# A change to a kernel

A Trainium2 kernel in Tile for eight cores. Each change is traced through the code before it is run; then its result is given, and at the end why.

## The inputs

From the reference program:

~~~python
kernel_name = 'mk_decoder_postln_d1_seqx_r8_ff77a2'
~~~

The reference program's inputs, by name, type and shape, before any split over the cores:

~~~text
x: bfloat16 [128, 64, 128]
ctx_1024: bfloat16 [128, 64, 128]
L0_attn_W_in: bfloat16 [384, 128]
L0_attn_W_out: bfloat16 [128, 128]
L0_attn_ln_g: bfloat16 [128]
L0_attn_ln_b: bfloat16 [128]
L0_xattn_ln1_g: bfloat16 [128]
L0_xattn_ln1_b: bfloat16 [128]
L0_xattn_ln2_g: bfloat16 [128]
L0_xattn_ln2_b: bfloat16 [128]
L0_xattn_Wq: bfloat16 [128, 1024]
L0_xattn_Wkv: bfloat16 [128, 2048]
L0_xattn_Wo: bfloat16 [1024, 128]
L0_ffn_W1: bfloat16 [8, 128, 512]
L0_ffn_b1: bfloat16 [8, 512]
L0_ffn_W2: bfloat16 [8, 512, 128]
L0_ffn_b2: bfloat16 [8, 128]
L0_ffn_Wg: bfloat16 [128, 8]
L0_ffn_bg: bfloat16 [8]
~~~

## The kernel

This version passes the check below.

~~~python
import numpy as np
import ml_dtypes
from concourse import mybir
FP = mybir.dt.float32
BF = mybir.dt.bfloat16
AF = mybir.ActivationFunctionType
ALU = mybir.AluOpType
AX = mybir.AxisListType
LAG = 6
NT = 8
EPS = 1e-5
TRUE_MAX = False
V_ON_DVE = (3,)
BLOCKS = [(0, 4), (4, 4)]
def input_shard_spec():
    ax = ("core_a", "core_b", "hbm")
    return {"x": (ax, None, None), "ctx_1024": (ax, None, None)}
def kernel(tc, ins, outs):
    with tc.nc.allow_low_precision(reason="bf16 matmul operands"):
        _body(tc, ins, outs)
def _tables():
    inv = 1.0 / 10000.0 ** (np.arange(0, 64, 2, dtype=np.float32) / 64)
    fr = np.arange(64, dtype=np.float32)[:, None] * inv[None, :]
    fr = np.repeat(fr, 2, axis=-1)
    sg = np.tile(np.array([-1.0, 1.0], np.float32), 32)
    cs = np.concatenate([np.cos(fr), np.sin(fr) * sg], axis=1)
    cs = np.concatenate([cs, cs], axis=0)
    blk = np.kron(np.eye(2), np.ones((64, 64)))
    eye = np.eye(128)
    return np.concatenate([eye, 2 * eye, blk, cs], axis=1).astype(ml_dtypes.bfloat16)
def _sel():
    s = np.zeros((16, 16, 128), np.float32)
    for j in range(16):
        s[j, j, :] = 1.0
    return s.reshape(16, 2048).astype(ml_dtypes.bfloat16)
def _body(tc, ins, outs):
    nc = tc.nc
    V, S, G, T = nc.vector, nc.scalar, nc.gpsimd, nc.tensor
    tab_d = nc.inline_tensor(_tables(), name="tab_const")
    sel_d = nc.inline_tensor(_sel(), name="sel_const")
    with (
        tc.sbuf_pool(name="const", bufs=1) as cp,
        tc.sbuf_pool(name="w2", bufs=2) as wp,
        tc.sbuf_pool(name="w3", bufs=3) as wp3,
        tc.sbuf_pool(name="w6", bufs=6) as wp6,
        tc.psum_pool(name="pb", bufs=4) as pb,
        tc.psum_pool(name="pm", bufs=4) as pm,
    ):
        xv = ins["x"].rearrange("b s d -> (b s) d").rearrange("(t p) d -> p t d", p=128)
        cv = ins["ctx_1024"].rearrange("b s d -> (b s) d").rearrange("(t p) d -> p t d", p=128)
        X = cp.tile([128, NT, 128], BF, name="X")
        C = cp.tile([128, NT, 128], BF, name="C")
        tab = cp.tile([128, 512], BF, name="tab")
        win = cp.tile([128, 3, 128], BF, name="win")
        vecA = cp.tile([2, 128], BF, name="vecA")
        vecB = cp.tile([4, 128], BF, name="vecB")
        wq = cp.tile([128, 1024], BF, name="wq")
        wkv = cp.tile([128, 2048], BF, name="wkv")
        wout = cp.tile([128, 128], BF, name="wout")
        for i, n in enumerate(["L0_attn_ln_g", "L0_attn_ln_b"]):
            nc.scalar.dma_start(out=vecA[i:i + 1, :], in_=ins[n][:].unsqueeze(0))
        nc.sync.dma_start(out=X[:, 0:2, :], in_=xv[:, 0:2, :])
        nc.sync.dma_start(out=tab[:], in_=tab_d[:, :])
        nc.sync.dma_start(out=win[:], in_=ins["L0_attn_W_in"].rearrange("(c p) d -> p c d", p=128))
        nc.sync.dma_start(out=X[:, 2:4, :], in_=xv[:, 2:4, :])
        nc.sync.dma_start(out=C[:, 0:2, :], in_=cv[:, 0:2, :])
        nc.sync.dma_start(out=wq[:], in_=ins["L0_xattn_Wq"][:, :])
        nc.sync.dma_start(out=wkv[:], in_=ins["L0_xattn_Wkv"][:, :])
        for i, n in enumerate(["L0_xattn_ln1_g", "L0_xattn_ln1_b", "L0_xattn_ln2_g", "L0_xattn_ln2_b"]):
            nc.scalar.dma_start(out=vecB[i:i + 1, :], in_=ins[n][:].unsqueeze(0))
        nc.sync.dma_start(out=wout[:], in_=ins["L0_attn_W_out"][:, :])
        nc.sync.dma_start(out=C[:, 2:4, :], in_=cv[:, 2:4, :])
        nc.sync.dma_start(out=X[:, 4:8, :], in_=xv[:, 4:8, :])
        nc.sync.dma_start(out=C[:, 4:8, :], in_=cv[:, 4:8, :])
        wo = cp.tile([128, 8, 128], BF, name="wo")
        nc.sync.dma_start(out=wo[:], in_=ins["L0_xattn_Wo"].rearrange("(p c) d -> p c d", c=8))
        if TRUE_MAX:
            sel = cp.tile([16, 16, 128], BF, name="sel")
            nc.sync.dma_start(out=sel[:].rearrange("p a b -> p (a b)"), in_=sel_d[:, :])
        wg = cp.tile([128, 8], BF, name="wg")
        nc.sync.dma_start(out=wg[:], in_=ins["L0_ffn_Wg"][:, :])
        bg = cp.tile([1, 8], BF, name="bg")
        nc.sync.dma_start(out=bg[:], in_=ins["L0_ffn_bg"][:].unsqueeze(0))
        b2 = cp.tile([8, 128], BF, name="b2")
        nc.sync.dma_start(out=b2[:], in_=ins["L0_ffn_b2"][:, :])
        b1r = cp.tile([8, 512], BF, name="b1r")
        nc.sync.dma_start(out=b1r[:], in_=ins["L0_ffn_b1"][:, :])
        w1 = cp.tile([128, 8, 512], BF, name="w1")
        nc.sync.dma_start(out=w1[:], in_=ins["L0_ffn_W1"].rearrange("e d f -> d e f"))
        w2 = cp.tile([128, 8, 4, 128], BF, name="w2")
        nc.sync.dma_start(out=w2[:], in_=ins["L0_ffn_W2"].rearrange("e (p c) d -> p e c d", c=4))
        idn, idn2, blk = tab[:, 0:128], tab[:, 128:256], tab[:, 256:384]
        cos, sin = tab[:, 384:448], tab[:, 448:512]
        nh = cp.tile([128, 16], FP, name="nh")
        V.memset(nh[:], -0.5)
        ones = cp.tile([128, 128], BF, name="ones")
        V.memset(ones[:], 1.0)
        NV = 8
        Vt = cp.tile([128, NV, 16, 66], BF, name="Vt")
        V.memset(Vt[:, :, :, 64:66], 1.0)
        X2T = cp.tile([128, NT * 128], BF, name="X2T")
        warm = cp.tile([128, 1], FP, name="warm")
        S.activation(warm[:], nh[:, 0:1], AF.Exp)
        def rstd(out, var, n, eps=EPS):
            ve = wp6.tile([128, 16], FP, name="ve")
            V.tensor_scalar(ve[:, 0:n], var, scalar1=eps, scalar2=None, op0=ALU.add)
            G.tensor_tensor(out, ve[:, 0:n], nh[:, 0:n], op=ALU.pow)
        col = cp.tile([128, 6], FP, name="col")
        winT = cp.tile([128, 384], BF, name="winT")
        woutT = cp.tile([128, 128], BF, name="woutT")
        KVT = cp.tile([128, 16, 128], BF, name="KVT")
        X1 = cp.tile([128, NT, 128], BF, name="X1")
        Mt = cp.tile([128, 16, 128], BF, name="Mt")
        def stats(src, n):
            mv = wp6.tile([128, 4, 2], FP, name="mv")
            for i in range(n):
                st = wp6.tile([128, 6], FP, name="st")
                V.bn_stats(st[:], src(i))
                V.bn_aggr(mv[:, i, :], st[:])
            return mv
        def lnapply(eng, out, src, mean, rs):
            eng.tensor_scalar(out, src, scalar1=mean, scalar2=rs, op0=ALU.subtract, op1=ALU.mult)
        def vec_cols(v, i0, n):
            pv = pm.tile([128, 8], BF, name="m")
            T.transpose(pv[:, 0:n], v[:], idn[0:n, 0:n])
            V.tensor_copy(col[:, i0:i0 + n], pv[:, 0:n])
        def win_prep():
            pw = pm.tile([128, 512], BF, name="m")
            for c in range(3):
                T.transpose(pw[:, c * 128:(c + 1) * 128], win[:, c, :], idn)
            V.tensor_copy(winT[:], pw[:, 0:384])
        def wout_prep():
            pw2 = pm.tile([128, 128], BF, name="m")
            T.transpose(pw2[:], wout[:], idn)
            S.copy(woutT[:], pw2[:])
        ops = []
        def at(when, fn):
            ops.append((when, len(ops), fn))
        class Rec:
            pass
        def stage1(g, T0):
            t0 = 2 * g
            r = Rec()
            first = g < 2
            def s_x():
                r.mv = stats(lambda i: X[:, t0 + i, :], 2)
                r.rs = wp.tile([128, 2], FP, name="rsx")
                rstd(r.rs[:], r.mv[:, 0:2, 1], 2)
            def s_c():
                r.mc = stats(lambda i: C[:, t0 + i, :], 2)
                r.rc = wp.tile([128, 2], FP, name="rsc")
                rstd(r.rc[:], r.mc[:, 0:2, 1], 2)
            def s_zx():
                r.z = wp.tile([128, 2, 128], BF, name="zx")
                for i in range(2):
                    lnapply(V if first else G, r.z[:, i, :], X[:, t0 + i, :], r.mv[:, i, 0:1], r.rs[:, i:i + 1])
            def s_zc():
                r.zc = wp.tile([128, 2, 128], BF, name="zc")
                for i in range(2):
                    lnapply(V if g == 0 else G, r.zc[:, i, :], C[:, t0 + i, :], r.mc[:, i, 0:1], r.rc[:, i:i + 1])
            def s_xt():
                p = pm.tile([128, 2, 128], BF, name="m")
                for i in range(2):
                    T.transpose(p[:, i, :], r.z[:, i, :], idn)
                r.xnT = wp.tile([128, 2, 128], BF, name="xnT")
                S.activation(r.xnT[:], p[:], AF.Identity, scale=col[:, 0:1], bias=col[:, 1:2])
                r.qkv = wp.tile([128, 2, 384], BF, name="qkv")
                r.ss = wp.tile([128, 2, 2], FP, name="ss")
                r.rn = wp.tile([128, 2, 2], FP, name="rn")
            def s_ct():
                pc = pm.tile([128, 2, 128], BF, name="m")
                for i in range(2):
                    T.transpose(pc[:, i, :], r.zc[:, i, :], idn)
                S.activation(KVT[:, 2 * t0:2 * t0 + 4, 0:64], pc[:].rearrange("p t (b k) -> p (t b) k", b=2), AF.Identity, scale=col[:, 2:3], bias=col[:, 3:4])
            def s_qkv(i):
                pq = pb.tile([128, 512], FP, name="b")
                T.matmul(pq[:, 0:384], lhsT=r.xnT[:, i, :], rhs=winT[:], start=True, stop=True)
                S.copy(r.qkv[:, i, :], pq[:, 0:384])
            def s_ss(i):
                for j in range(2):
                    sq = wp.tile([128, 128], BF, name="sq")
                    hv = r.qkv[:, i, j * 128:(j + 1) * 128]
                    V.tensor_tensor_reduce(out=sq[:], in0=hv, in1=hv, op0=ALU.mult, op1=ALU.add, scale=1.0, scalar=1e-6, accum_out=r.ss[:, i, j:j + 1])
            def s_rn():
                G.tensor_tensor(r.rn[:].rearrange("p a b -> p (a b)"), r.ss[:].rearrange("p a b -> p (a b)"), nh[:, 0:4], op=ALU.pow)
            def s_rot():
                qk4 = r.qkv[:, :, 0:256].rearrange("p t (q r) -> p t q r", q=2)[:, :, :, 0:64]
                t2 = wp.tile([128, 2, 2, 64], BF, name="t2")
                E = V
                sn2 = sin.rearrange("p (i two) -> p i two", two=2)
                src = qk4.rearrange("p t q (i two) -> p t q i two", two=2)
                dst = t2[:].rearrange("p t q (i two) -> p t q i two", two=2)
                for o in range(2):
                    E.tensor_tensor(dst[:, :, :, :, o], src[:, :, :, :, 1 - o], sn2[:, :, o].unsqueeze(1).unsqueeze(1).to_broadcast([128, 2, 2, 32]), op=ALU.mult)
                E.tensor_tensor(qk4, qk4, cos.unsqueeze(1).unsqueeze(1).to_broadcast([128, 2, 2, 64]), op=ALU.mult)
                E.tensor_tensor(qk4, qk4, t2[:], op=ALU.add)
            def s_kv():
                r.kvp = wp.tile([128, 2, 128], BF, name="kvp")
                for i in range(2):
                    V.scalar_tensor_tensor(r.kvp[:, i, :], in0=r.qkv[:, i, 128:256], scalar=r.rn[:, i, 1:2], in1=r.qkv[:, i, 256:384], op0=ALU.mult, op1=ALU.mult)
            def s_pa():
                r.pa = pm.tile([128, 2, 128], FP, name="m")
                T.matmul(r.pa[:].rearrange("p a b -> p (a b)"), lhsT=blk, rhs=r.kvp[:].rearrange("p a b -> p (a b)"), start=True, stop=True)
                r.y = wp.tile([128, 2, 128], BF, name="y")
                for i in range(2):
                    V.scalar_tensor_tensor(r.y[:, i, :], in0=r.qkv[:, i, 0:128], scalar=r.rn[:, i, 0:1], in1=r.pa[:, i, :], op0=ALU.mult, op1=ALU.mult)
            def s_yt():
                py = pm.tile([128, 2, 128], BF, name="m")
                for i in range(2):
                    T.transpose(py[:, i, :], r.y[:, i, :], idn)
                r.yT = wp.tile([128, 2, 128], BF, name="yT")
                S.copy(r.yT[:], py[:])
            def s_u():
                r.pu = pm.tile([128, 2, 128], FP, name="m")
                for i in range(2):
                    T.matmul(r.pu[:, i, :], lhsT=r.yT[:, i, :], rhs=woutT[:], start=True, stop=False)
                    T.matmul(r.pu[:, i, :], lhsT=idn2, rhs=X[:, t0 + i, :], start=False, stop=True)
                r.mu = stats(lambda i: r.pu[:, i, :], 2)
                ve2 = wp.tile([128, 2, 2], FP, name="ve2")
                V.tensor_scalar(ve2[:, 0, :], r.mu[:, 0:2, 1], scalar1=EPS, scalar2=None, op0=ALU.add)
                V.tensor_scalar(ve2[:, 1, :], r.mu[:, 0:2, 1], scalar1=1.0 + EPS, scalar2=EPS * EPS, op0=ALU.mult, op1=ALU.add)
                r.rs2 = wp.tile([128, 2, 2], FP, name="rs2")
                r.cc = wp.tile([128, 2], FP, name="cc")
                G.tensor_tensor(r.rs2[:].rearrange("p a b -> p (a b)"), ve2[:].rearrange("p a b -> p (a b)"), nh[:, 0:4], op=ALU.pow)
                G.tensor_tensor(r.cc[:], r.rs2[:, 0, :], r.rs2[:, 1, :], op=ALU.mult)
                G.tensor_tensor(r.cc[:], r.cc[:], ve2[:, 1, :], op=ALU.mult)
            def s_zl():
                r.zl = wp.tile([128, 2, 128], BF, name="zl")
                for i in range(2):
                    lnapply(V, r.zl[:, i, :], r.pu[:, i, :], r.mu[:, i, 0:1], r.rs2[:, 1, i:i + 1])
            def s_lt():
                pl = pm.tile([128, 2, 128], BF, name="m")
                for i in range(2):
                    T.transpose(pl[:, i, :], r.zl[:, i, :], idn)
                S.activation(KVT[:, 2 * t0:2 * t0 + 4, 64:128], pl[:].rearrange("p t (b k) -> p (t b) k", b=2), AF.Identity, scale=col[:, 4:5], bias=col[:, 5:6])
            def s_x1():
                for i in range(2):
                    G.tensor_scalar(X1[:, t0 + i, :], r.zl[:, i, :], scalar1=r.cc[:, i:i + 1], scalar2=None, op0=ALU.mult)
            if g == 0:
                T0 = 0
                plan = [(-20, s_x), (-18, s_zx), (-16, s_xt), (-15.8, s_c), (-15, lambda: s_qkv(0)), (-14.5, lambda: s_qkv(1)),
                        (-13.8, lambda: s_ss(0)), (-13, lambda: s_ss(1)), (-12.8, s_rn), (-12.7, s_rot), (-12.6, s_zc), (-10, s_kv), (-9, s_pa),
                        (-8.9, s_ct), (-7.5, s_yt), (-6, s_u), (-5.5, s_zl), (-5, s_lt), (2.5, s_x1)]
            elif g == 1:
                T0 = 0
                plan = [(-15.9, s_x), (-14, s_zx), (-13, s_xt), (-10.3, lambda: s_qkv(0)), (-9.8, lambda: s_qkv(1)),
                        (-5.95, lambda: s_ss(0)), (-5.94, lambda: s_ss(1)), (-5.9, s_rn), (-5.3, s_rot), (-4.5, s_kv), (-4.4, s_c), (-4.3, s_zc),
                        (0.5, s_pa), (1.5, s_yt), (2.2, s_ct), (2.5, s_u), (4, s_zl), (5, s_lt), (5.5, s_x1)]
            else:
                plan = [(0, s_x), (1.5, s_zx), (1.9, s_c), (4, s_xt), (4.2, s_zc), (5, lambda: s_qkv(0)), (6, lambda: s_qkv(1)),
                        (6.9, lambda: s_ss(0)), (7.4, lambda: s_ss(1)), (7.45, s_rn), (8.2, s_rot), (7.3, s_ct), (9.2, s_kv), (10, s_pa),
                        (11.5, s_yt), (13, s_u), (15, s_zl), (16, s_lt), (16.5, s_x1)]
            for (dt, fn) in plan:
                at(T0 + dt + 0.05, fn)
        qT = cp.tile([128, 8, 128], BF, name="qT")
        kT = cp.tile([128, 8, 128], BF, name="kT")
        def wm_t(src, dst, half):
            p = pm.tile([128, 4, 128], BF, name="m")
            for c in range(4):
                cc = 4 * half + c
                T.transpose(p[:, c, :], src[:, cc * 128:(cc + 1) * 128], idn)
            S.copy(dst[:, 4 * half:4 * half + 4, :], p[:])
        def wm_m(half):
            mv = Mt[:].rearrange("p (c two) d -> p c two d", two=2)
            pe = pb.tile([128, 4, 128], FP, name="b")
            pd = pb.tile([128, 4, 128], FP, name="b")
            for k in range(4):
                c = 4 * half + k
                T.matmul(pe[:, k, :], lhsT=qT[0:64, c, :], rhs=kT[0:64, c, :], start=True, stop=True)
                T.matmul(pd[:, k, :], lhsT=qT[64:128, c, :], rhs=kT[64:128, c, :], start=True, stop=True)
            S.copy(mv[:, 4 * half:4 * half + 4, 0, :], pe[:])
            S.copy(mv[:, 4 * half:4 * half + 4, 1, :], pd[:])
        X2 = cp.tile([128, NT, 128], BF, name="X2")
        gates = cp.tile([128, NT, 8], FP, name="gates")
        acc = cp.tile([128, NT, 128], FP, name="acc")
        tiles = {}
        def a_init(t):
            st = Rec()
            st.QK = wp3.tile([128, 2, 16, 64], BF, name="QK")
            if TRUE_MAX:
                st.mx = wp3.tile([128, 16], FP, name="mx")
            tiles[t] = st
        def a_qk(t, i):
            st = tiles[t]
            lT = KVT[:, 2 * t:2 * t + 2, 64:128]
            p = pb.tile([128, 4, 128], FP, name="b")
            for h in range(4):
                T.matmul(p[:, h, :], lhsT=Mt[:, i * 4 + h, :], rhs=lT, start=True, stop=True)
            S.copy(st.QK[:, :, i * 4:i * 4 + 4, :].rearrange("p b h q -> p h b q"), p[:].rearrange("p h (b q) -> p h b q", b=2))
        def a_v(t, i):
            b, n = i // 2, i % 2
            vs = (2 * t + b) % NV
            p = pb.tile([128, 512], FP, name="b")
            T.matmul(p[:], lhsT=KVT[:, 2 * t + b, :], rhs=wkv[:, 1024 + n * 512:1024 + (n + 1) * 512], start=True, stop=True)
            dst = Vt[:, vs, 8 * n:8 * n + 8, 0:64]
            src = p[:].rearrange("p (h d) -> p h d", h=8)
            if i in V_ON_DVE:
                V.tensor_copy(dst, src)
            else:
                S.copy(dst, src)
        def a_max(t, i):
            st = tiles[t]
            p = pb.tile([128, 4, 128], FP, name="b")
            for b in range(2):
                for k in range(2):
                    T.matmul(p[:, b * 2 + k, :], lhsT=st.QK[:, b, 4 * i + 2 * k:4 * i + 2 * k + 2, :], rhs=KVT[:, 2 * t + b, :], start=True, stop=True)
            V.reduce_max(st.mx[:, 4 * i:4 * i + 4], p[:], axis=AX.X)
        def a_maxT(t):
            st = tiles[t]
            nm = wp.tile([128, 16], BF, name="nm")
            V.tensor_scalar(nm[:], st.mx[:], scalar1=-1.0, scalar2=None, op0=ALU.mult)
            p = pm.tile([16, 128], BF, name="m")
            T.transpose(p[:], nm[:], idn)
            st.mT = wp3.tile([16, 128], BF, name="mT")
            V.tensor_copy(st.mT[:], p[:])
        def b_s(t, i):
            st = tiles[t]
            if i == 0:
                st.PT = wp.tile([128, 4, 2, 4, 64], BF, name="PT")
                st.On = wp.tile([128, 16, 64], BF, name="On")
            p = pb.tile([128, 2, 4, 64], FP, name="b")
            for b in range(2):
                T.matmul(p[:, b], lhsT=KVT[:, 2 * t + b, :], rhs=st.QK[:, b, 4 * i:4 * i + 4, :], start=True, stop=not TRUE_MAX)
                if TRUE_MAX:
                    for k in range(2):
                        T.matmul(p[:, b, 2 * k:2 * k + 2, :], lhsT=sel[:, i * 4 + b * 2 + k, :], rhs=st.mT[:], start=False, stop=(k == 1))
            S.activation(st.PT[:, i].rearrange("p b h q -> p (b h q)"), p[:].rearrange("p b h q -> p (b h q)"), AF.Exp, scale=0.125)
        def b_o(t, i):
            st = tiles[t]
            p = pm.tile([128, 4, 66], FP, name="m")
            for h in range(4):
                for b in range(2):
                    T.matmul(p[64 * b:64 * b + 64, h, 0:65], lhsT=st.PT[:, i, b, h, :], rhs=Vt[:, (2 * t + b) % NV, 4 * i + h, 0:65], start=True, stop=True)
            r = wp.tile([128, 4], FP, name="r")
            V.reciprocal(r[:], p[:, :, 64])
            V.tensor_tensor(st.On[:, 4 * i:4 * i + 4, :], p[:, :, 0:64], r[:].unsqueeze(2).to_broadcast([128, 4, 64]), op=ALU.mult)
        def c_piece(t, i):
            st = tiles[t]
            if i == 0:
                pt = pm.tile([128, 8, 128], BF, name="m")
                Of = st.On[:].rearrange("p h d -> p (h d)").rearrange("p (j c) -> p c j", c=8)
                for c in range(8):
                    T.transpose(pt[:, c, :], Of[:, c, :], idn)
                st.OT = wp.tile([128, 8, 128], BF, name="OT")
                V.tensor_copy(st.OT[:], pt[:])
            elif i == 1:
                st.pu = pm.tile([128, 128], FP, name="m")
                for c in range(8):
                    T.matmul(st.pu[:], lhsT=st.OT[:, c, :], rhs=wo[:, c, :], start=(c == 0), stop=False)
                T.matmul(st.pu[:], lhsT=idn, rhs=X1[:, t, :], start=False, stop=True)
                st.mv = stats(lambda _: st.pu[:], 1)
                st.rs = wp.tile([128, 1], FP, name="rso")
                rstd(st.rs[:], st.mv[:, 0, 1:2], 1)
            elif i == 2:
                lnapply(V, X2[:, t, :], st.pu[:], st.mv[:, 0, 0:1], st.rs[:])
            else:
                p2 = pm.tile([128, 128], BF, name="m")
                T.transpose(p2[:], X2[:, t, :], idn)
                V.tensor_copy(X2T[:, t * 128:(t + 1) * 128], p2[:])
        def toks(blkno, w):
            t0, nb = BLOCKS[blkno]
            return X2T[:, t0 * 128:(t0 + nb) * 128].rearrange("p (j w) -> p w j", w=nb)[:, w, :]
        rts = {}
        def r_logits(bi):
            t0, nb = BLOCKS[bi]
            rt = rts[bi] = Rec()
            pg = pm.tile([128, 4, 8], FP, name="m")
            for w in range(nb):
                T.matmul(pg[:, w, :], lhsT=toks(bi, w), rhs=wg[:], start=True, stop=False)
                T.matmul(pg[:, w, :], lhsT=ones[0:1, :], rhs=bg[:], start=False, stop=True)
            lg = rt.lg = wp.tile([128, 4, 8], FP, name="lg")
            V.tensor_copy(lg[:, 0:nb, :], pg[:, 0:nb, :])
            m8 = rt.m8 = wp.tile([128, 4, 8], FP, name="m8")
            for w in range(nb):
                V.max(out=m8[:, w, :], in_=lg[:, w, :])
            df = wp.tile([128, 4], FP, name="df")
            V.tensor_tensor(df[:, 0:nb], m8[:, 0:nb, 0], m8[:, 0:nb, 1], op=ALU.subtract)
            th = rt.th = wp.tile([128, 4], FP, name="th")
            S.activation(th[:, 0:nb], df[:, 0:nb], AF.Tanh, scale=0.5)
        def r_gates(bi):
            t0, nb = BLOCKS[bi]
            rt = rts[bi]
            lg, m8, th = rt.lg, rt.m8, rt.th
            g2 = wp.tile([128, 4], FP, name="g2")
            V.tensor_scalar(g2[:, 0:nb], th[:, 0:nb], scalar1=-0.5, scalar2=0.5, op0=ALU.mult, op1=ALU.add)
            eq = wp.tile([128, 4, 8], FP, name="eq")
            ge = wp.tile([128, 4, 8], FP, name="ge")
            def bc(ap):
                return ap.unsqueeze(2).to_broadcast([128, nb, 8])
            V.tensor_tensor(eq[:, 0:nb], lg[:, 0:nb], bc(m8[:, 0:nb, 0]), op=ALU.is_equal)
            V.tensor_tensor(ge[:, 0:nb], lg[:, 0:nb], bc(m8[:, 0:nb, 1]), op=ALU.is_ge)
            V.tensor_tensor(eq[:, 0:nb], eq[:, 0:nb], bc(th[:, 0:nb]), op=ALU.mult)
            V.tensor_tensor(eq[:, 0:nb], eq[:, 0:nb], bc(g2[:, 0:nb]), op=ALU.add)
            V.tensor_tensor(gates[:, t0:t0 + nb, :], eq[:, 0:nb], ge[:, 0:nb], op=ALU.mult)
            gb = rt.gb = wp.tile([128, 4, 8], BF, name="gb")
            V.tensor_copy(gb[:, 0:nb], gates[:, t0:t0 + nb, :])
        def r_gt(bi):
            t0, nb = BLOCKS[bi]
            rt = rts[bi]
            gb = rt.gb
            pgt = pm.tile([8, 4, 128], BF, name="m")
            for w in range(nb):
                T.transpose(pgt[:, w, :], gb[:, w, :], idn)
            gT = rt.gT = wp.tile([8, 4, 128], BF, name="gT")
            V.tensor_copy(gT[:, 0:nb], pgt[:, 0:nb])
        def r_acc(bi):
            t0, nb = BLOCKS[bi]
            gT = rts[bi].gT
            pz = pm.tile([128, 4, 128], FP, name="m")
            for w in range(nb):
                T.matmul(pz[:, w, :], lhsT=gT[:, w, :], rhs=b2[:], start=True, stop=False)
                T.matmul(pz[:, w, :], lhsT=toks(bi, w), rhs=idn, start=False, stop=True)
            V.tensor_copy(acc[:, t0:t0 + nb, :], pz[:, 0:nb])
        hs = {}
        def f_h(bi, e, c):
            t0, nb = BLOCKS[bi]
            n = nb * 128
            if c == 0:
                hs[bi, e] = wp3.tile([128, 4, 512], BF, name="hT")
            w1e = w1[:, e, :].rearrange("p (j c) -> p c j", c=4)
            p = pb.tile([128, 512], FP, name="b")
            T.matmul(p[:, 0:n], lhsT=w1e[:, c, :], rhs=X2T[:, t0 * 128:t0 * 128 + n], start=True, stop=True)
            S.activation(hs[bi, e][:, c, 0:n], p[:, 0:n], AF.Gelu, bias=b1c[:, c, e:e + 1])
        def f_y(bi, e, w):
            t0, nb = BLOCKS[bi]
            n = nb * 128
            py = pm.tile([128, 1, 128], FP, name="m")
            hv = hs[bi, e][:, :, 0:n].rearrange("p c (j w) -> p c w j", w=nb)
            for c in range(4):
                T.matmul(py[:, 0, :], lhsT=hv[:, c, w, :], rhs=w2[:, e, c, :], start=(c == 0), stop=(c == 3))
            t = t0 + w
            V.scalar_tensor_tensor(acc[:, t, :], in0=py[:, 0, :], scalar=gates[:, t, e:e + 1], in1=acc[:, t, :], op0=ALU.mult, op1=ALU.add)
        of = outs[0].rearrange("(r b) s d -> r (b s) d", r=8)
        fin = {}
        def f_stat(t):
            fin[t] = stats(lambda i: acc[:, t, :], 1)
        def f_norm(bi, w0, n):
            t0, nb = BLOCKS[bi]
            rs = wp3.tile([128, 4], FP, name="rsf")
            ve = wp6.tile([128, 16], FP, name="ve")
            for i in range(n):
                V.tensor_scalar(ve[:, i:i + 1], fin[t0 + w0 + i][:, 0, 1:2], scalar1=EPS, scalar2=None, op0=ALU.add)
            G.tensor_tensor(rs[:, 0:n], ve[:, 0:n], nh[:, 0:n], op=ALU.pow)
            X3 = cp.tile([128, n, 128], BF, name=f"X3_{bi}_{w0}")
            for i in range(n):
                t = t0 + w0 + i
                lnapply(V, X3[:, i, :], acc[:, t, :], fin[t][:, 0, 0:1], rs[:, i:i + 1])
            every = cp.tile([128, 8, n, 128], BF, name=f"every{bi}_{w0}")
            with tc.collective(replica_groups=[list(range(8))], shared_outs=[every[:]], sems=1) as cc:
                (recv,) = cc.sems
                inc = cc.remote_dma_broadcast_einops(every[:], X3[:], remote_sem=recv, repeat="R p t f -> S p R t f")
                cc.wait_inc(recv, inc, acquire=[every[:]])
            dst = of[:, t0 * 128:(t0 + nb) * 128, :].rearrange("r (p w) d -> p r w d", w=nb)[:, :, w0:w0 + n, :].rearrange("p r w d -> p r (w d)")
            nc.sync.dma_start(out=dst, in_=every[:].rearrange("p r w d -> p r (w d)"))
        b1c = cp.tile([128, 4, 8], FP, name="b1c")
        def bias1():
            p = pm.tile([128, 4, 8], BF, name="m")
            b1v = b1r[:].rearrange("e (p c) -> e c p", c=4)
            for c in range(4):
                T.transpose(p[:, c, :], b1v[:, c, :], idn[0:8, 0:8])
            V.tensor_copy(b1c[:], p[:])
        ET = mybir.EngineType
        LB = 2 if TRUE_MAX else 1
        at(-19.9, win_prep)
        at(-17.5, lambda: vec_cols(vecA, 0, 2))
        at(-12.5, lambda: wm_t(wq, qT, 0))
        at(-11.5, lambda: wm_t(wq, qT, 1))
        at(-10.5, wout_prep)
        at(-9.5, lambda: wm_t(wkv, kT, 0))
        at(-8.5, lambda: wm_t(wkv, kT, 1))
        at(-12.65, lambda: vec_cols(vecB, 2, 4))
        at(-6.5, lambda: wm_m(0))
        at(-5.5, lambda: wm_m(1))
        for g in range(4):
            stage1(g, (0, 0, -0.5, 7)[g])
        for t in range(NT):
            at(4 * t - 0.01, lambda t=t: a_init(t))
            for i in range(4):
                n = 4 * t + i
                at(n + 0.2, lambda t=t, i=i: a_qk(t, i))
                at(n + 0.6, lambda t=t, i=i: a_v(t, i))
                if TRUE_MAX:
                    at(n + 1.5, lambda t=t, i=i: a_max(t, i))
                m = n + 4 * LB
                at(m + 0.4, lambda t=t, i=i: b_s(t, i))
                at(m + 2.1, lambda t=t, i=i: b_o(t, i))
            if TRUE_MAX:
                at(4 * t + 6, lambda t=t: a_maxT(t))
            m = 4 * (t + LB)
            at(m + 6.7, lambda t=t: c_piece(t, 0))
            at(m + 8.7, lambda t=t: c_piece(t, 1))
            at(m + 10.7, lambda t=t: c_piece(t, 2))
            at(m + 11.7, lambda t=t: c_piece(t, 3))
        at(20.8, bias1)
        n = 4 * (NT + LB) - 0.05
        for bi, m in ((0, 4 * (4 + LB) + 9.4), (1, n + 11.4)):
            for d, fn in ((0, r_logits), (1, r_gates), (2.2, r_gt), (3.2, r_acc)):
                at(m + d * 0.8, lambda fn=fn, bi=bi: fn(bi))
        for bi, (t0, nb) in enumerate(BLOCKS):
            dt = 0.13 * nb
            for e in range(8):
                for c in range(4):
                    at(n, lambda bi=bi, e=e, c=c: f_h(bi, e, c))
                    if c < nb:
                        at(n + LAG * dt + 0.01, lambda bi=bi, e=e, c=c: f_y(bi, e, c))
                    n += dt
            m = n + (LAG - 4) * dt
            for w0 in range(0, nb, 2):
                at(m + (w0 + 1) * dt + 0.015, lambda bi=bi, w0=w0: (f_stat(BLOCKS[bi][0] + w0), f_stat(BLOCKS[bi][0] + w0 + 1)))
                at(m + (w0 + 1) * dt + 0.016, lambda bi=bi, w0=w0: f_norm(bi, w0, 2))
        ops.sort(key=lambda o: (o[0], o[1]))
        with tc.manual_schedule(engines={ET.PE, ET.Activation, ET.DVE, ET.Pool}):
            for (_, _, fn) in ops:
                fn()
~~~

## The check

Each version is built for the chip and then run in the instruction-level simulator with its race detector on. The run must end, and the outputs must be finite and agree with the reference within bounds. A version can fail by a data race, a semaphore race, a deadlock, NaN or inf, wrong values, a read of memory that it has not written, or a refusal by the build. The simulator fills memory that was never written with NaN and refuses most reads of bytes that still belong to an earlier tile. Tile gives a tile its slot at its first write; tiles of one tag take their slots in the order in which the code first writes them, while other ready work may be reordered; a deadlock over slots is found when the kernel is built.

## Change 1, to the kernel above

~~~diff
--- before.py
+++ after.py
@@ -7,6 +7,7 @@
 ALU = mybir.AluOpType
 AX = mybir.AxisListType
 LAG = 6
+M1 = 99
 NT = 8
 EPS = 1e-5
 TRUE_MAX = False
@@ -57,18 +58,18 @@
         wq = cp.tile([128, 1024], BF, name="wq")
         wkv = cp.tile([128, 2048], BF, name="wkv")
         wout = cp.tile([128, 128], BF, name="wout")
-        for i, n in enumerate(["L0_attn_ln_g", "L0_attn_ln_b"]):
-            nc.scalar.dma_start(out=vecA[i:i + 1, :], in_=ins[n][:].unsqueeze(0))
         nc.sync.dma_start(out=X[:, 0:2, :], in_=xv[:, 0:2, :])
         nc.sync.dma_start(out=tab[:], in_=tab_d[:, :])
         nc.sync.dma_start(out=win[:], in_=ins["L0_attn_W_in"].rearrange("(c p) d -> p c d", p=128))
+        for i, n in enumerate(["L0_attn_ln_g", "L0_attn_ln_b"]):
+            nc.sync.dma_start(out=vecA[i:i + 1, :], in_=ins[n][:].unsqueeze(0))
         nc.sync.dma_start(out=X[:, 2:4, :], in_=xv[:, 2:4, :])
         nc.sync.dma_start(out=C[:, 0:2, :], in_=cv[:, 0:2, :])
         nc.sync.dma_start(out=wq[:], in_=ins["L0_xattn_Wq"][:, :])
         nc.sync.dma_start(out=wkv[:], in_=ins["L0_xattn_Wkv"][:, :])
+        nc.sync.dma_start(out=wout[:], in_=ins["L0_attn_W_out"][:, :])
         for i, n in enumerate(["L0_xattn_ln1_g", "L0_xattn_ln1_b", "L0_xattn_ln2_g", "L0_xattn_ln2_b"]):
-            nc.scalar.dma_start(out=vecB[i:i + 1, :], in_=ins[n][:].unsqueeze(0))
-        nc.sync.dma_start(out=wout[:], in_=ins["L0_attn_W_out"][:, :])
+            nc.sync.dma_start(out=vecB[i:i + 1, :], in_=ins[n][:].unsqueeze(0))
         nc.sync.dma_start(out=C[:, 2:4, :], in_=cv[:, 2:4, :])
         nc.sync.dma_start(out=X[:, 4:8, :], in_=xv[:, 4:8, :])
         nc.sync.dma_start(out=C[:, 4:8, :], in_=cv[:, 4:8, :])
@@ -134,6 +135,8 @@
             T.transpose(pw2[:], wout[:], idn)
             S.copy(woutT[:], pw2[:])
         ops = []
+        def us(x):
+            return (x - 22.4) / 1.5
         def at(when, fn):
             ops.append((when, len(ops), fn))
         class Rec:
@@ -153,7 +156,7 @@
             def s_zx():
                 r.z = wp.tile([128, 2, 128], BF, name="zx")
                 for i in range(2):
-                    lnapply(V if first else G, r.z[:, i, :], X[:, t0 + i, :], r.mv[:, i, 0:1], r.rs[:, i:i + 1])
+                    lnapply(V if g < 2 else G, r.z[:, i, :], X[:, t0 + i, :], r.mv[:, i, 0:1], r.rs[:, i:i + 1])
             def s_zc():
                 r.zc = wp.tile([128, 2, 128], BF, name="zc")
                 for i in range(2):
@@ -180,9 +183,10 @@
                 for j in range(2):
                     sq = wp.tile([128, 128], BF, name="sq")
                     hv = r.qkv[:, i, j * 128:(j + 1) * 128]
-                    V.tensor_tensor_reduce(out=sq[:], in0=hv, in1=hv, op0=ALU.mult, op1=ALU.add, scale=1.0, scalar=1e-6, accum_out=r.ss[:, i, j:j + 1])
+                    V.tensor_tensor_reduce(out=sq[:], in0=hv, in1=hv, op0=ALU.mult, op1=ALU.add, scale=1.0, scalar=1e-6, accum_out=r.ss[:, j, i:i + 1])
             def s_rn():
-                G.tensor_tensor(r.rn[:].rearrange("p a b -> p (a b)"), r.ss[:].rearrange("p a b -> p (a b)"), nh[:, 0:4], op=ALU.pow)
+                for j in (1, 0):
+                    G.tensor_tensor(r.rn[:, j, :], r.ss[:, j, :], nh[:, 0:2], op=ALU.pow)
             def s_rot():
                 qk4 = r.qkv[:, :, 0:256].rearrange("p t (q r) -> p t q r", q=2)[:, :, :, 0:64]
                 t2 = wp.tile([128, 2, 2, 64], BF, name="t2")
@@ -197,13 +201,13 @@
             def s_kv():
                 r.kvp = wp.tile([128, 2, 128], BF, name="kvp")
                 for i in range(2):
-                    V.scalar_tensor_tensor(r.kvp[:, i, :], in0=r.qkv[:, i, 128:256], scalar=r.rn[:, i, 1:2], in1=r.qkv[:, i, 256:384], op0=ALU.mult, op1=ALU.mult)
+                    V.scalar_tensor_tensor(r.kvp[:, i, :], in0=r.qkv[:, i, 128:256], scalar=r.rn[:, 1, i:i + 1], in1=r.qkv[:, i, 256:384], op0=ALU.mult, op1=ALU.mult)
             def s_pa():
                 r.pa = pm.tile([128, 2, 128], FP, name="m")
                 T.matmul(r.pa[:].rearrange("p a b -> p (a b)"), lhsT=blk, rhs=r.kvp[:].rearrange("p a b -> p (a b)"), start=True, stop=True)
                 r.y = wp.tile([128, 2, 128], BF, name="y")
                 for i in range(2):
-                    V.scalar_tensor_tensor(r.y[:, i, :], in0=r.qkv[:, i, 0:128], scalar=r.rn[:, i, 0:1], in1=r.pa[:, i, :], op0=ALU.mult, op1=ALU.mult)
+                    V.scalar_tensor_tensor(r.y[:, i, :], in0=r.qkv[:, i, 0:128], scalar=r.rn[:, 0, i:i + 1], in1=r.pa[:, i, :], op0=ALU.mult, op1=ALU.mult)
             def s_yt():
                 py = pm.tile([128, 2, 128], BF, name="m")
                 for i in range(2):
@@ -221,9 +225,8 @@
                 V.tensor_scalar(ve2[:, 1, :], r.mu[:, 0:2, 1], scalar1=1.0 + EPS, scalar2=EPS * EPS, op0=ALU.mult, op1=ALU.add)
                 r.rs2 = wp.tile([128, 2, 2], FP, name="rs2")
                 r.cc = wp.tile([128, 2], FP, name="cc")
-                G.tensor_tensor(r.rs2[:].rearrange("p a b -> p (a b)"), ve2[:].rearrange("p a b -> p (a b)"), nh[:, 0:4], op=ALU.pow)
-                G.tensor_tensor(r.cc[:], r.rs2[:, 0, :], r.rs2[:, 1, :], op=ALU.mult)
-                G.tensor_tensor(r.cc[:], r.cc[:], ve2[:, 1, :], op=ALU.mult)
+                r.ve2 = ve2
+                G.tensor_tensor(r.rs2[:, 1, :], ve2[:, 1, :], nh[:, 0:2], op=ALU.pow)
             def s_zl():
                 r.zl = wp.tile([128, 2, 128], BF, name="zl")
                 for i in range(2):
@@ -234,22 +237,25 @@
                     T.transpose(pl[:, i, :], r.zl[:, i, :], idn)
                 S.activation(KVT[:, 2 * t0:2 * t0 + 4, 64:128], pl[:].rearrange("p t (b k) -> p (t b) k", b=2), AF.Identity, scale=col[:, 4:5], bias=col[:, 5:6])
             def s_x1():
+                G.tensor_tensor(r.rs2[:, 0, :], r.ve2[:, 0, :], nh[:, 0:2], op=ALU.pow)
+                G.tensor_tensor(r.cc[:], r.rs2[:, 0, :], r.rs2[:, 1, :], op=ALU.mult)
+                G.tensor_tensor(r.cc[:], r.cc[:], r.ve2[:, 1, :], op=ALU.mult)
                 for i in range(2):
                     G.tensor_scalar(X1[:, t0 + i, :], r.zl[:, i, :], scalar1=r.cc[:, i:i + 1], scalar2=None, op0=ALU.mult)
             if g == 0:
                 T0 = 0
-                plan = [(-20, s_x), (-18, s_zx), (-16, s_xt), (-15.8, s_c), (-15, lambda: s_qkv(0)), (-14.5, lambda: s_qkv(1)),
-                        (-13.8, lambda: s_ss(0)), (-13, lambda: s_ss(1)), (-12.8, s_rn), (-12.7, s_rot), (-12.6, s_zc), (-10, s_kv), (-9, s_pa),
-                        (-8.9, s_ct), (-7.5, s_yt), (-6, s_u), (-5.5, s_zl), (-5, s_lt), (2.5, s_x1)]
+                plan = [(us(11), s_x), (us(12.6), s_zx), (us(13.2), s_xt), (us(13.7), s_c), (us(14.2), lambda: s_qkv(0)), (us(14.6), lambda: s_qkv(1)),
+                        (us(15.1), lambda: s_ss(0)), (us(15.6), lambda: s_ss(1)), (us(15.9), s_rn), (us(16.1), s_rot), (us(17.0), s_kv), (us(17.1), s_pa),
+                        (us(17.2), s_zc), (us(17.9), s_ct), (us(18.5), s_yt), (us(19.0), s_u), (us(21.0), s_zl), (us(21.5), s_lt), (5.5, s_x1)]
             elif g == 1:
                 T0 = 0
-                plan = [(-15.9, s_x), (-14, s_zx), (-13, s_xt), (-10.3, lambda: s_qkv(0)), (-9.8, lambda: s_qkv(1)),
-                        (-5.95, lambda: s_ss(0)), (-5.94, lambda: s_ss(1)), (-5.9, s_rn), (-5.3, s_rot), (-4.5, s_kv), (-4.4, s_c), (-4.3, s_zc),
-                        (0.5, s_pa), (1.5, s_yt), (2.2, s_ct), (2.5, s_u), (4, s_zl), (5, s_lt), (5.5, s_x1)]
+                plan = [(us(13.1), s_x), (us(14.6), s_zx), (us(15.1), s_xt), (us(16.0), lambda: s_qkv(0)), (us(16.3), lambda: s_qkv(1)),
+                        (us(18.6), lambda: s_ss(0)), (us(18.7), lambda: s_ss(1)), (us(18.8), s_rn), (us(20.2), s_rot), (us(21.8), s_kv), (0.15, s_pa), (0.65, s_c),
+                        (0.9, s_yt), (0.95, s_zc), (1.5, s_u), (2.6, s_zl), (3.2, s_lt), (3.3, s_ct), (7.5, s_x1)]
             else:
                 plan = [(0, s_x), (1.5, s_zx), (1.9, s_c), (4, s_xt), (4.2, s_zc), (5, lambda: s_qkv(0)), (6, lambda: s_qkv(1)),
                         (6.9, lambda: s_ss(0)), (7.4, lambda: s_ss(1)), (7.45, s_rn), (8.2, s_rot), (7.3, s_ct), (9.2, s_kv), (10, s_pa),
-                        (11.5, s_yt), (13, s_u), (15, s_zl), (16, s_lt), (16.5, s_x1)]
+                        (11.1, s_yt), (12.2, s_u), (13.7, s_zl), (14.4, s_lt), (17.5, s_x1)]
             for (dt, fn) in plan:
                 at(T0 + dt + 0.05, fn)
         qT = cp.tile([128, 8, 128], BF, name="qT")
@@ -461,18 +467,18 @@
             V.tensor_copy(b1c[:], p[:])
         ET = mybir.EngineType
         LB = 2 if TRUE_MAX else 1
-        at(-19.9, win_prep)
-        at(-17.5, lambda: vec_cols(vecA, 0, 2))
-        at(-12.5, lambda: wm_t(wq, qT, 0))
-        at(-11.5, lambda: wm_t(wq, qT, 1))
-        at(-10.5, wout_prep)
-        at(-9.5, lambda: wm_t(wkv, kT, 0))
-        at(-8.5, lambda: wm_t(wkv, kT, 1))
-        at(-12.65, lambda: vec_cols(vecB, 2, 4))
-        at(-6.5, lambda: wm_m(0))
-        at(-5.5, lambda: wm_m(1))
+        at(us(11.8), win_prep)
+        at(us(12.0), lambda: vec_cols(vecA, 0, 2))
+        at(us(15.5), lambda: wm_t(wq, qT, 0))
+        at(us(16.6), lambda: wm_t(wq, qT, 1))
+        at(us(16.9), lambda: wm_t(wkv, kT, 0))
+        at(us(17.25), wout_prep)
+        at(us(17.3), lambda: vec_cols(vecB, 2, 4))
+        at(us(18.7), lambda: wm_t(wkv, kT, 1))
+        at(us(19.5), lambda: wm_m(0))
+        at(us(20.3), lambda: wm_m(1))
         for g in range(4):
-            stage1(g, (0, 0, -0.5, 7)[g])
+            stage1(g, (0, 0, 0.8, 8.3)[g])
         for t in range(NT):
             at(4 * t - 0.01, lambda t=t: a_init(t))
             for i in range(4):
@@ -510,5 +516,9 @@
                 at(m + (w0 + 1) * dt + 0.016, lambda bi=bi, w0=w0: f_norm(bi, w0, 2))
         ops.sort(key=lambda o: (o[0], o[1]))
         with tc.manual_schedule(engines={ET.PE, ET.Activation, ET.DVE, ET.Pool}):
-            for (_, _, fn) in ops:
+            for (when, _, fn) in ops:
+                if when < M1:
+                    fn()
+        for (when, _, fn) in ops:
+            if when >= M1:
                 fn()
~~~

### Trace

**Step 1. Hunks in order.**
- `M1 = 99`: a constant used by the final loop.
- The six vector loads (`vecA`, `vecB`) move from `nc.scalar` to `nc.sync`; `wout` now precedes `vecB`.
- `us(x)` is added.
- `s_zx` tests `g < 2` in place of `first`.
- `s_ss`, `s_rn`, `s_kv`, `s_pa`: `ss` and `rn` go from [i, j] to [j, i]; one Pool pow becomes two.
- `s_u` and `s_x1`: the pow for `rs2[:, 0]` and both `cc` products move to `s_x1`; `r.ve2` is kept. Tags `ve2`, `rs2`, `cc`.
- Plans and prep times are redrawn; group offsets are 0.8 and 8.3.
- The final loop splits at `M1`.

**Step 2. The loads.** The destinations are the same rows, `vecA[i:i + 1, :]` and `vecB[i:i + 1, :]`. Both old and new issuers are HWDGE, and the Trainium skill's DMA page allows plain copies there. Does a consumer rely on queue order? `T.transpose(pv[:, 0:n], v[:], ...)` reads the tile, so Tile places a wait on each load's completion. No dtype changes. Nothing is lost.

**Step 3. The split loop.** Could an op land at or above 99? The FFN starts at 4*(8+1)-0.05 = 35.95. Each block adds 8*4*0.52 = 16.64, so n ends at 69.23. The last `f_norm` sits at 69.23 + 1.04 + 3*0.52 + 0.016, about 71.8. Every op is below 99, and the second loop calls nothing.

**Step 4. Transposed `ss` and `rn`.** `accum_out=r.ss[:, j, i:i + 1]` fills (0,0),(1,0) for i=0 and (0,1),(1,1) for i=1. `for j in (1, 0)` raises `r.ss[:, j, :]`, shape [128,2], against `nh[:, 0:2]`, also [128,2]. `s_kv` takes `r.rn[:, 1, i:i + 1]`, the k norm of tile i, and `s_y` inside `s_pa` takes `r.rn[:, 0, i:i + 1]`, the q norm. All four entries are written before the pow and each reader has the right one. Operands are SBUF fp32, so the Pool has no PSUM access here.

**Step 5. Split `rs2`.** `s_u` writes both halves of `ve2` and `rs2[:, 1, :]`. `s_zl` reads only `r.rs2[:, 1, i:i + 1]`. `s_x1` writes `rs2[:, 0, :]`, then `cc` = rs2_0*rs2_1, then times `ve2[:, 1]`, then the two X1 rows. The formula is unchanged. Could the half `rs2[:, 0]` be read unwritten? Its only reader is the next line after its pow.

**Step 6. Lifetimes in two-slot tags.** `ve2`, `rs2` and `zl` now live to `s_x1`. First writes of `ve2`, by `s_u`: g0 -2.22, g1 1.55, g2 13.05, g3 20.55. Last reads, in `s_x1`: g0 5.55, g1 7.55, g2 18.35, g3 25.85. g2 needs g0's slot: 5.55 < 13.05. g3 needs g1's: 7.55 < 20.55. `zl` is written at -0.88, 2.65, 14.55, 22.05 and closes the same way. `cc` is created in `s_u` but first written at 5.55, 7.55, 18.35, 25.85; the order agrees with creation and each read follows at once.

**Step 7. Preparatory order, in the `us` scale (plan entries shift by 0.075).** 11.075 x0; 11.8 win_prep; 12.0 vecA; 12.675 zx0; 13.175 x of g1; 13.275 xt0; 13.775 c0; 14.275 and 14.675 qkv of g0; 14.675 zx1; 15.175 ss0 and xt1; 15.5 wq half 0; 15.675 ss; 15.975 rn; 16.075 and 16.375 qkv of g1; 16.175 rot0; 16.6 wq half 1; 16.9 wkv half 0; 17.075 kv0; 17.175 pa0; 17.25 wout; 17.275 zc0; 17.3 vecB; 17.975 ct0; 18.575 yt0; 18.7 wkv half 1; 19.075 u0; 19.5 and 20.3 wm_m; 21.075 zl0; 21.575 lt0; 21.875 kv1.

Is any read ahead of its writer? `col[:, 0:2]` (12.0) precedes xt0; `winT` (11.8) precedes qkv; `woutT` (17.25) precedes u0; `col[:, 2:6]` (17.3) precedes ct0 and lt0. `wm_m(0)` needs halves 0 of `qT` and `kT` (15.5, 16.9); `wm_m(1)` needs halves 1 (16.6, 18.7). `ss` precedes the in-place rotation in both groups (g1: 18.675, 18.775 against 20.275). Each is ordered.

**Step 8. Feeding attention.** `a_qk(0, 0)` at 0.2 reads KVT rows 0:2, written by lt0 at -0.55 with context from ct0 at -2.95. `a_qk(2, 0)` at 8.2 needs g1's lt 3.25; `a_v(2, 0)` at 8.6 needs ct 3.35. g2: lt 15.25, ct 8.15, against `a_qk(4, 0)` at 16.2. g3: lt 22.75, ct 15.65, against `a_qk(6, 0)` at 24.2. X1: writes 5.55, 7.55, 18.35, 25.85; reads by `c_piece(t, 1)` at 12.7, 20.7, 28.7, 36.7. The nearest margin is g2's lt, and it holds.

**Step 9. Other two-slot tags.** `qkv`: 14.275 to 17.175 (us) for g0, 16.075 (us) to op time 0.2 for g1, g2 begins 5.85. `rn`: g1 ends 0.2, g2 begins 8.3. `zc`: g0 ends at ct0, g1 1.0 to 3.35, g2 5.05 to 8.15, g3 12.55. `rsc` for g2 at 2.75 needs only g0's, dead since zc0. `mv` has six slots; around 0.7 to 2.75 the order is c1, x2, u1, c2, with at most four open. No third tile arrives while two are held.

**Step 10. PSUM tag "m", four banks.** Only `pu` tiles span ops. g0's runs u0 to zl0 with only `pb` users between. g1's runs 1.55 to 2.65 with only `pb` users between. g2: `c_piece(0, 1)` opens at 12.7, g2's at 13.05, `b_o` at 13.1 and 14.1; zl releases at 14.55 and piece 2 at 14.7, before `b_o` at 15.1. g3: opens 20.55, `c_piece(2, 1)` 20.7, bias1 20.8, `b_o` 21.1; the next, `b_o` at 22.1, follows zl at 22.05; lt at 22.75 follows piece 2 at 22.7. Even strict rotation asks for a slot only after its release is issued, narrowly. `pb` tiles are all read within their own op, at most two open in `wm_m`. No cycle appears.

**Step 11. Banks and engines.** The accumulation pair in `s_u` still runs group by group (`start=True` then `stop=True`) before the next i. New Pool neighbours in `s_x1` have true dependences through `rs2` and `cc`, which Tile tracks; each works on the same partitions in each op, so the Q7-core warning on the GPSIMD page is not triggered.

**Step 12. Weighing.** No fault was met. The riskiest new access is the late pair `r.ve2` and `rs2[:, 0]` in `s_x1`, closed by g2's `s_u` at 13.05 coming after g0's `s_x1` at 5.55. The tight slot turn at 22.05 and 22.1 also closes. The forecast is that this reordering builds, ends and agrees with the reference.

Verdict before the run: it passes the check (chance of passing: 92 in 100).

### Result

The version passed the check.

## Why change 1 passed

A near version read memory that it had not written, or went out of bounds:

~~~text
concourse.bass_interp.WorkerFailure: Worker process crashed during simulation: 1 (exit code 1), 2 (exit code 1), 3 (exit code 1), 4 (exit code 1), 5 (exit code 1), 6 (exit code 1), 7 (exit code 1), 8 (exit code 1)
Worker 1 raised RuntimeError: Attempt to read data for sbuf tensor KVT_164 (id: 30) accessed memory that's uninitialized
(The other workers' errors are in this exception's `raised`, and on stderr.)
~~~

From that version to this one:

~~~diff
--- before.py
+++ after.py
@@ -256,5 +256,5 @@
                 plan = [(0, s_x), (1.5, s_zx), (1.9, s_c), (4, s_xt), (4.2, s_zc), (5, lambda: s_qkv(0)), (6, lambda: s_qkv(1)),
                         (6.9, lambda: s_ss(0)), (7.4, lambda: s_ss(1)), (7.45, s_rn), (8.2, s_rot), (7.3, s_ct), (9.2, s_kv), (10, s_pa),
-                        (11.5, s_yt), (13, s_u), (15, s_zl), (16, s_lt), (17.5, s_x1)]
+                        (11.1, s_yt), (12.2, s_u), (13.7, s_zl), (14.4, s_lt), (17.5, s_x1)]
             for (dt, fn) in plan:
                 at(T0 + dt + 0.05, fn)
@@ -479,5 +479,5 @@
         at(us(20.3), lambda: wm_m(1))
         for g in range(4):
-            stage1(g, (0, 0, 0.3, 8)[g])
+            stage1(g, (0, 0, 0.8, 8.3)[g])
         for t in range(NT):
             at(4 * t - 0.01, lambda t=t: a_init(t))
~~~

The order of `ops` is the only thing that puts a KVT write before its read: the sorted list is traced inside `tc.manual_schedule`, and a wait on a writer needs that writer earlier in the list. The sort and the loop are in the code; that a wait is drawn from the accesses already traced on a tile is how Tile tracks dependences.

The easiest break is group 2. `a_qk(4, 0)` runs at 16.2 and reads `KVT[:, 2 * t:2 * t + 2, 64:128]`, rows 8 and 9, which only group 2's `s_lt` writes. Here `s_lt` falls at 0.8 + 14.4 + 0.05 = 15.25, so the write comes first.

In the near version the same op fell at 0.3 + 16 + 0.05 = 16.35, after the read at 16.2, with no earlier writer of those columns. The message says a read of `KVT_164` was "uninitialized"; it names no instruction, but the times leave one pair, `s_lt` of group 2 and `a_qk(4, 0)`: groups 0 and 1 are scheduled as in the version that passed, and every other read of group 2's or group 3's rows comes after its write. Group 3 was in time there: 8 + 16 + 0.05 = 24.05 before 24.2.

The entry `(14.4, s_lt)` is what repairs it. The offset hunk alone would move `s_lt` to 16.85, still late (not run). In the kernel before change 1, the offset -0.5 put it at 15.55.

On a chip. No chip run of this version is shown, and a pass in the simulator leaves that open.

The trace in hindsight. The forecast was right. Step 8 decided it: it set group 2's write at 15.25 against the read at 16.2, the pair that the near version reversed.

Step 8 is false in "The nearest margin is g2's lt": that margin is 0.95, while group 0's is 0.75, from -0.55 to 0.2.

Step 4 names an `s_y` inside `s_pa`; no such op exists, and the reader is the `r.y` line of `s_pa`. The index it gives is right.

Step 10 omits `c_piece(1, 0)` at 14.7 and `c_piece(3, 0)` at 22.7. Each takes an "m" tile at the nominal time at which piece 2 releases one, and was added later in the list. The pass settles that these turns do not deadlock.

Step 12 names `r.ve2` as the riskiest access; the near run points to KVT.

To carry over. When scheduling times or group offsets are edited, add offset, entry and constant for each producer and compare the sum with the first consumer's time, for every group: in a hand-ordered list, a write traced after its read leaves nothing to wait on.
